# A change to a kernel

A Trainium2 kernel in raw Bass. Each change is traced through the code before it is run; then its result is given, and at the end why.

## The inputs

From the reference program:

~~~python
kernel_name = 'mk_adaln_d1_jaxref_r4_47b42b'
~~~

The reference program's inputs, by name, type and shape:

~~~text
L0_attn_input_: float32 [4, 512, 512]
L0_attn_in_proj_w: float32 [3136, 512]
L0_attn_conv1d_weight: float32 [2048, 1, 4]
L0_attn_conv1d_bias: float32 [2048]
L0_attn_z_bias: float32 [1024]
L0_attn_D: float32 [64]
L0_attn_out_proj_w: float32 [512, 1024]
L0_ffn_weight: float32 [512, 512]
L0_ffn_bias: float32 [512]
L0_c: float32 [4, 512]
L0_wmod: float32 [512, 3072]
~~~

## The kernel

This version passes the check below. Parts that the changes do not touch are left out, as marked.

~~~python
from contextlib import ExitStack
import concourse.bass as bass
from concourse import mybir
F32 = mybir.dt.float32
F32R = mybir.dt.float32r
ALU = mybir.AluOpType
ACT = mybir.ActivationFunctionType
P = 128
NB, L, D = 4, 512, 512
DI, NG, NS, NH = 1024, 8, 64, 64
HD = DI // NH
HG = NH // NG
KC = D // P
Q = 64
NC = L // Q
GP = NG // 2
U_TOK = 2 * Q
UPS = L // U_TOK
STEPS = GP * NB
NU = STEPS * UPS
NT = 6
KS = 4
BIG = 16384.0
DT_MAX = 87.0
EPS = 1e-5
R_NEG, R_POS, R_ALL = 64, 80, 84
class Step:
    def __init__(self, gp, b):
        self.gp, self.b = gp, b
    def n(self, per_step, off):
        return self.gp * (4 * per_step) + (per_step * self.b + off)
    def next(self):
        return Step(self.gp, self.b + 1) if self.b < 3 else Step(self.gp + 1, 0)
    def prev(self):
        return Step(self.gp, self.b - 1) if self.b else Step(self.gp - 1, 3)
    @property
    def par(self):
        return self.b % 2
def wait(eng, sem, count):
    if not isinstance(count, int) or count > 0:
        eng.wait_ge(sem, count)
class Shared:
    pass
def overlaid(nc, ctx, name, shape):
    with nc.sbuf_tensor(name, shape, F32R) as early:
        pass
    late = ctx.enter_context(nc.sbuf_tensor(name + "_place", shape, F32))
    return early, late
def adaln_kernel(nc, x, w_in, conv_w, conv_b, z_bias, d_skip, w_out, w_ffn, b_ffn, cond, w_mod, out):
    with ExitStack() as ctx:
        s = Shared()
        def sb(name, shape, dt=F32):
            return ctx.enter_context(nc.sbuf_tensor(name, shape, dt))
        s.bank = [ctx.enter_context(nc.psum_tensor(f"bank{i}", [P, 512], F32)) for i in range(6)]
        s.pair = ctx.enter_context(nc.psum_tensor("pair", [P, 2, 512], F32))
        s.bank += [s.pair[:, 0, :], s.pair[:, 1, :]]
        s.ident = sb("ident", [P, P])
# ... lines 58 to 69 left out
        s.d_y = [ctx.enter_context(nc.semaphore(f"d_y{t}")) for t in range(4)]
        s.d_x = [ctx.enter_context(nc.semaphore(f"d_x{t}")) for t in range(4)]
        s.y_d = nc.dram_tensor("y_scratch", (NG * P, NB * L), F32).ap()
        s.ea_d = nc.dram_tensor("ea_scratch", (NB * NH, L), F32).ap()
        s.dd_d = nc.dram_tensor("dd_scratch", (NB * NH, L), F32).ap()
        s.a_d = nc.dram_tensor("a_scratch", (2, NB * NH, L), F32).ap()
        s.na_d = nc.dram_tensor("na_scratch", (2, NB * NH, L), F32).ap()
        s.cd_d = nc.dram_tensor("cd_scratch", (NH, NB * NC), F32).ap()
        s.g_d = nc.dram_tensor("gate_scratch", (2, NB, D), F32).ap()
        with ExitStack() as main_ctx:
            def sbm(name, shape, dt=F32):
                return main_ctx.enter_context(nc.sbuf_tensor(name, shape, dt))
# ... lines 82 to 89 left out
def tile_rows(gp, t):
    if t < 2:
        return (2 * gp + t) * P
    if t < 4:
        return gp * P + (DI if t == 2 else DI + NG * NS)
    return (2 * gp + t - 4) * P + DI + 2 * NG * NS
def prologue(nc, s, x, w_in, conv_w, conv_b, z_bias, d_skip, cond, w_mod):
    with ExitStack() as ctx:
        def sb(name, shape, dt=F32):
            return ctx.enter_context(nc.sbuf_tensor("p_" + name, shape, dt))
        def sem(name):
            return ctx.enter_context(nc.semaphore("p_" + name))
# ... lines 102 to 111 left out
        rows, rabs, rsg = sb("rows", [NB, 2, D]), sb("rabs", [NB, 2, D]), sb("rsg", [NB, 2, D])
# ... lines 113 to 115 left out
        R_, E_, DEN, SV, TT_, PL, DT, TMP = [sb(f"a{i}", [P, 2, L]) for i in range(8)]
# ... lines 117 to 131 left out
        N_SMALL = 10 + 2
        A_SUM, A_END, A_LO, A_DD = 17, 18, 19, 21
        B_HI, B_EA, B_CD, B_WE, B_NEG = 1, 2, 3, 4, 5
        SEC = [1, 0, 4, 3, 2, 5]
        MOD, DTB, GATE, WB, WE = (s.bank[6], s.bank[2]), s.bank[0:2], s.bank[3:5], s.bank[5:7], (s.bank[7], s.bank[0])
# ... lines 137 to 141 left out
            def load_x(i):
                if i >= 4:
                    sp.wait_ge(ln_n, i - 3)
                sp.dma_start(xt[:, i % 4, :], xv[i]).then_inc(d_x[i % 4], 16)
            def load_section(n):
                if n >= 2:
                    sp.wait_ge(mod_pe, n - 1)
                sp.dma_start(wm[:, n % 2, :, :], wmv[:, :, SEC[n] * D:(SEC[n] + 1) * D]).then_inc(d_wm[n % 2], 16)
            def load_weights(t):
                if t >= 2:
                    sp.wait_ge(wt_pe, 2 * (t - 2) + 2)
                sp.dma_start(wraw[:, t % 2, :], w_in[tile_rows(0, t):tile_rows(0, t) + P, :]).then_inc(d_w[t % 2], 16)
# ... lines 154 to 190 left out
        def _(pool):
# ... lines 192 to 201 left out
            def low_part(n):
                b, k = n // KC, n % KC
                pool.wait_ge(h_act, n + 1)
                pool.tensor_tensor(s.h_lo[:, b, k, :], hf[:, n % 2, :], s.h_hi[:, b, k, :].bitcast(F32),
                                   ALU.subtract).then_inc(h_lo[0], 1)
# ... lines 207 to 253 left out
            def negate(pb):
                pool.wait_ge(a_act[pb], B_CD)
                pool.wait_ge(a_v[pb], A_LO)
                pool.tensor_scalar(PL[:, pb, :], SV[:, pb, :], -1.0, None, ALU.mult).then_inc(a_pool[pb], 1)
            def weights(n):
                t, w = n // 2, slice(2 * (n % 2), 2 * (n % 2) + 2)
                pool.wait_ge(w_act, n + 1)
                pool.tensor_tensor(s.w_lo[:, t, w, :], wst[:, n % 2, :].rearrange("p (k r) -> p k r", k=2),
                                   s.w_hi[:, t, w, :].bitcast(F32), ALU.subtract).then_inc(w_pool, 1)
# ... lines 263 to 269 left out
        def _(dve):
            dve.wait_ge(d_c, 16)
            dve.wait_ge(th_ready, 1)
            dve.scalar_tensor_tensor(out=sc4, in0=th4, scalar=1.0, in1=c4,
                                     op0=ALU.add, op1=ALU.mult).then_inc(sc_ready, 1)
            dve.wait_ge(sct_pe, 1)
            dve.tensor_scalar(scT[:, :, :], s.bank[4][:, 0:KC * NB].rearrange("p (k b) -> p k b", k=KC),
                              0.5, None, ALU.mult).then_inc(sct_ready, 1)
            def modulation(n):
                dve.wait_ge(mod_pe, n // 2 * 2 + 2)
                dve.tensor_scalar(s.mod_t[:, n, :, :],
                                  MOD[n // 2][:, n * KC * NB:(n + 1) * KC * NB].rearrange("p (k b) -> p k b", k=KC),
                                  1.0 - n % 2, None, ALU.add).then_inc(mod_ready, 1)
            def statistics(i):
                dve.wait_ge(d_x[i % 4], 16 * (i // 4 + 1))
                dve.bn_stats(st[:, i % 2, :], xt[:, i % 4, :]).then_inc(ln_bn, 1)
                dve.wait_ge(ln_bn, i + 1)
                if i >= 2:
                    dve.wait_ge(ln_rs, i - 1)
                    dve.wait_ge(ln_n, i - 1)
                dve.bn_aggr(mv[:, i % 2, :], st[:, i % 2, :]).then_inc(ln_st, 1)
            def normalize(i):
                dve.wait_ge(ln_rs, i + 1)
                if i >= 2:
                    dve.wait_ge(t_pe, i - 1)
                dve.tensor_scalar(xn[:, i % 2, :], xt[:, i % 4, :], mv[:, i % 2, 0:1], rstd[:, i % 2, 1:2],
                                  ALU.subtract, ALU.mult).then_inc(ln_n, 1)
            def low_part(n):
                b, k = n // KC, n % KC
                dve.wait_ge(h_act, n + 1)
                dve.tensor_tensor(s.h_lo[:, b, k, :], hf[:, n % 2, :], s.h_hi[:, b, k, :].bitcast(F32),
                                  ALU.subtract).then_inc(h_lo[1], 1)
# ... lines 302 to 315 left out
            dve.wait_ge(d_small, 16 * N_SMALL)
            dve.tensor_scalar(s.gpc[:, :, :], s.gpc[:, :, :], 0.5, None, ALU.mult).then_inc(gpc_half, 1)
            done = [0, 0]
            def link(pb, ins):
                done[pb] += 1
                ins.then_inc(a_v[pb], 1)
            def linked(pb):
                dve.wait_ge(a_v[pb], done[pb])
            def half_of(pb):
                return (t[:, pb, :] for t in (R_, E_, DEN, SV, TT_, PL, DT, TMP))
# ... lines 326 to 392 left out
            dve.wait_ge(gate_v, 2)
            dve.tensor_scalar(rsg[:, :, :], rsg[:, :, :], -1.0, None, ALU.add).then_inc(gate_v, 1)
            dve.tensor_scalar(rabs[:, :, :], rabs[:, :, :], 0.25, None, ALU.max).then_inc(gate_v, 1)
            dve.wait_ge(gate_v, 4)
            for n in range(2):
                dve.tensor_tensor(rows[:, n, :], rsg[:, n, :], rabs[:, n, :], ALU.mult).then_inc(gate_ready, 1)
        @block.scalar
        def _(act):
# ... lines 401 to 418 left out
            act.activation(wa_hi[:, :, 64:128], s.bank[5][:, 0:KC * NH].rearrange("p (k h) -> p k h", k=KC),
                           ACT.Copy).then_inc(wa_act, 1)
            act.wait_ge(mod_ready, 2)
            def make_h(n):
                b, k = n // KC, n % KC
                act.wait_ge(t_pe, 4 * b + 4)
                scale, bias = s.mod_t[:, 0, k, b:b + 1], s.mod_t[:, 1, k, b:b + 1]
                act.activation(s.h_hi[:, b, k, :], s.bank[4 * (b % 2) + k][:, :], ACT.Identity, scale=scale, bias=bias).then_inc(h_hi, 1)
                if n >= 2:
                    act.wait_ge(h_lo[n % 2], n // 2)
                act.activation(hf[:, n % 2, :], s.bank[4 * (b % 2) + k][:, :], ACT.Identity, scale=scale, bias=bias).then_inc(h_act, 1)
            def softplus_inputs(pb):
                act.wait_ge(a_v[pb], 1)
                act.activation(E_[:, pb, :], DTB[pb][:, :], ACT.Abs).then_inc(a_exp[pb], 1)
                act.wait_ge(a_exp[pb], 1)
                act.activation(E_[:, pb, :], E_[:, pb, :], ACT.Exp, scale=-1.0).then_inc(a_exp[pb], 1)
            def decays(pb):
                act.wait_ge(a_v[pb], A_SUM)
                act.activation(E_[:, pb, :].bitcast(F32R), PL[:, pb, :], ACT.Copy).then_inc(a_act[pb], 1)
                act.activation(TT_[:, pb, :], PL[:, pb, :], ACT.Exp).then_inc(a_act[pb], 1)
                act.activation(cde[:, pb, :], PL[:, pb, :].rearrange("p (c q) -> p c q", q=Q)[:, :, Q - 1], ACT.Exp)\
                   .then_inc(a_act[pb], 1)
                act.wait_ge(a_v[pb], A_END)
                act.activation(TMP[:, pb, :], TMP[:, pb, :], ACT.Exp).then_inc(a_act[pb], 1)
                act.wait_ge(a_act[pb], B_HI)
                act.activation(R_[:, pb, :], E_[:, pb, :], ACT.Copy, scale=-1.0).then_inc(a_act[pb], 1)
            def end_decays(pb):
                act.wait_ge(we_pe, pb + 1)
                for i in range(UPS):
                    act.activation(s.wend[:, :, 2 * pb:2 * pb + 2, i, :],
                                   WE[pb][:, i * P:(i + 1) * P].rearrange("p (q g h) -> p g q h", q=2, g=GP),
                                   ACT.Copy).then_inc(we_ev, 1)
            def weights(n):
                t, hh = n // 2, n % 2
                act.wait_ge(wt_pe, n + 1)
                act.activation(s.w_hi[:, t, 2 * hh:2 * hh + 2, :],
                               WB[hh][:, 0:2 * P].rearrange("p (k r) -> p k r", k=2), ACT.Copy)
                if n >= 2:
                    act.wait_ge(w_pool, n - 1)
                act.activation(wst[:, hh, :], WB[hh][:, 0:2 * P], ACT.Copy).then_inc(w_act, 1)
            for n in range(16):
                make_h(n)
# ... lines 461 to 463 left out
            for i in range(2):
                act.activation(s.R[:, i, :, :].rearrange("p q n -> p (q n)"), stage[:, :], ACT.Copy).then_inc(kcopy, 1)
                act.activation(s.Lm[:, i, :, :].rearrange("p q n -> p (q n)"), lstage[:, :], ACT.Copy).then_inc(kcopy, 1)
            for n in range(2 * NT):
                weights(n)
# ... lines 469 to 482 left out
            def section(n):
                pe.wait_ge(d_wm[n % 2], 16 * (n // 2 + 1))
                if n >= 2:
                    pe.wait_ge(mod_ready, 2)
                for m in range(KC):
                    for k in range(KC):
                        ins = pe.matmul(MOD[n // 2][:, (n * KC + m) * NB:(n * KC + m + 1) * NB],
                                        wm[:, n % 2, k, m * P:(m + 1) * P], scT[:, k, :],
                                        start=(k == 0), stop=(k == KC - 1))
                ins.then_inc(mod_pe, 1)
            def turn(i):
                b = i // 4
                pe.wait_ge(ln_n, i + 1)
                if i == 4:
                    pe.wait_ge(mod_ready, 2)
                    pe.wait_ge(wa_dve, 1)
                if b >= 2 and i % 4 == 0:
                    pe.wait_ge(h_act, 4 * (b - 1))
                for k in range(KC):
                    ins = pe.transpose(s.bank[4 * (b % 2) + k][:, (i % 4) * P:(i % 4 + 1) * P], xn[:, i % 2, k * P:(k + 1) * P],
                                       s.ident[:, :])
                ins.then_inc(t_pe, 1)
# ... lines 505 to 517 left out
            def end_decays(pb):
                pe.wait_ge(a_act[pb], B_WE)
                for i in range(UPS):
                    ins = pe.transpose(WE[pb][:, i * P:(i + 1) * P], TMP[:, pb, i * P:(i + 1) * P], s.ident[:, :])
                ins.then_inc(we_pe, 1)
# ... lines 523 to 574 left out
TILES, PART_AT, TILE_END = tile_order()
TILE_NO = {nt: k for k, nt in enumerate(TILES)}
CONVS = [sum(t < 4 for _, t in TILES[:k]) for k in range(len(TILES) + 1)]
CONV_LAG = {0: 1, 1: 2, 2: 1, 3: 2}
TANH_LAG = {0: 3, 1: 4, 2: 3, 3: 4, 4: 2, 5: 2}
SILU_LAG = {0: 4, 1: 4, 2: 4, 3: 5, 4: 2, 5: 3}
def due(slot, lag):
    return [k for k, end in TILE_END.items() if TILES[k][1] in lag and end + lag[TILES[k][1]] == slot + 8]
W_ORDER = [0, 1, 2, 3, 5, 4]
W_AT = {16 + 15: 0, 32: 1, 35: 2, 36: 3, 39: 4, 40: 5, 43: 6, 44: 7, 59: 8, 60: 9, 63: 10, 64: 11}
def piece_at(slot):
    gp, r = slot // 64, slot % 64
    if r == 0 and gp > 0:
        return (gp - 1) * 12 + 11
    if r in W_AT and gp < GP - 1:
        return gp * 12 + W_AT[r]
    return None
def main_part(nc, s, x, w_in, w_out, w_ffn):
    with ExitStack() as ctx:
        def sb(name, shape, dt=F32):
            return ctx.enter_context(nc.sbuf_tensor("m_" + name, shape, dt))
        def sem(name):
            return ctx.enter_context(nc.semaphore("m_" + name))
        wraw = sb("wraw", [P, 2, D])
        wst = sb("wst", [P, 2, 2 * P])
        cd = sb("cd", [P, GP, HG, NB * NC])
        cv = sb("cv", [P, 3, L])
        xs, gate = sb("xs", [P, 2, 2, L]), sb("gate", [P, 2, L])
        Bt = sb("Bt", [P, 2, L])
        Ct = sb("Ct", [P, 2, 2, L])
        ea, dd = sb("ea", [P, 2, 2, L]), sb("dd", [P, 2, L])
        M = sb("M", [P, 2, 2, HG * Q])
        Xp = sb("Xp", [P, 2, 2 * HG, 32])
        Xw = sb("Xw", [P, 2, HG * HD])
        BTs = sb("BTs", [P, P])
        S, S1 = sb("S", [P, 4, HG * HD]), sb("S1", [P, 2, HG * HD])
        y1 = sb("y1", [P, 2, 2, L])
        t1 = sb("t1", [P, 2, L])
        A, DB, XT, GB, YS = s.bank[0:3], s.bank[3], s.bank[4], s.bank[5], s.pair
        cd_ready, zeroed = sem("cd_ready"), sem("zeroed")
        rl_ready, ea_ready, wraw_ready = ([sem(f"{n}{i}") for i in range(2)] for n in ("rl_ready", "ea_ready", "wraw_ready"))
        dd_ready = sem("dd_ready")
        in_done, lin_done, tap_done, conv_done, tanh_done, silu_done = (
            sem(n) for n in ("in_done", "lin_done", "tap_done", "conv_done", "tanh_done", "silu_done"))
        d_done, exp_done, xt_done, xp_done, xw_done, bt_done, bt_read, g_done, m_done = (
            sem(n) for n in ("d_done", "exp_done", "xt_done", "xp_done", "xw_done", "bt_done", "bt_read", "g_done", "m_done"))
# ... lines 621 to 624 left out
        NOUT, NW = 8, 12
        TW_AT = {62: (0, 1, 2, 3), 63: (4, 5, 6, 7)}
# ... lines 627 to 633 left out
        LAST = STEPS - 1
        def tok(u):
            return slice((u % UPS) * U_TOK, (u % UPS + 1) * U_TOK)
        def chunk(u, c):
            first = (u % UPS) * U_TOK + c * Q
            return slice(first, first + Q)
        def n_new(u, c):
            return (u // UPS) * (NC - 1) + min(2 * (u % UPS) + c + 1, NC - 1)
        @block.sync
        def _(sp):
# ... lines 644 to 652 left out
            def load_decays(u):
                gp, b = u // (NB * UPS), u // UPS % NB
                for c in range(2):
                    first = R_POS + 2 * c
                    sp.dma_start(s.R[first:first + 2, u % 2, :, :].bitcast(F32).rearrange("r q (h s) -> r (q h) s", s=Q),
                                 a_v[:, b, gp, :, chunk(u, c)]).then_inc(rl_ready[u % 2], 16)
                for r in range(2):
                    first = R_NEG + HG * r
                    sp.dma_start(s.Lm[first:first + HG, u % 2, :, :].bitcast(F32),
                                 na_v[r, b, gp, :, :, tok(u)]).then_inc(rl_ready[u % 2], 16)
            def load_scales(n):
                for q in range(2):
                    for_heads = ea_v[n % NB, n // NB, q].unsqueeze(1).broadcast_to([HG, HD, L])
                    sp.dma_start(ea[:, n % 2, q, :], for_heads).then_inc(ea_ready[n % 2], 16)
            def load_skips(n):
                wait(sp, t1_done, 2 * n)
                for q in range(2):
                    for_heads = dd_v[n % NB, n // NB, q].unsqueeze(1).broadcast_to([HG, HD, L])
                    sp.dma_start(dd[:, q, :], for_heads).then_inc(dd_ready, 16)
            def load_weights(gp, i):
                t = W_ORDER[i]
                src = w_x[gp, t] if t < 2 else w_bc[t - 2, gp] if t < 4 else w_z[gp, t - 4]
                if gp > 1 or i >= 2:
                    sp.wait_ge(w_pe, (gp - 1) * 12 + 2 * (i - 2) + 2)
                sp.dma_start(wraw[:, i % 2, :], src).then_inc(wraw_ready[i % 2], 16)
            def store(n):
                sp.wait_ge(y_out, 2 * n + 2)
                sp.dma_start(y_v[n // NB][:, :, n % NB * L:(n % NB + 1) * L], t1[:, :, :]).then_inc(y_stored, 16)
            for q in range(2):
                sp.dma_start(cd[64 * q:64 * q + 64, :, :, :],
                             cd_v[q].unsqueeze(0).broadcast_to([NS, GP, HG, NB * NC])).then_inc(cd_ready, 16)
            load_decays(0)
            load_decays(1)
# ... lines 686 to 723 left out
        def _(pe):
            def project(k, part):
                n, t = TILES[k]
                if part == 0:
                    if n % NB == 0 and n >= NB:
                        pe.wait_ge(w_lo_done, (n // NB - 1) * 12 + 2 * W_ORDER.index(t) + 2)
                    wait(pe, silu_done, k - 2)
                for m in range(6 * part, 6 * part + 6):
                    kc, w, h = m // 3, (s.w_hi, s.w_hi, s.w_lo)[m % 3], (s.h_hi, s.h_lo, s.h_hi)[m % 3]
                    ins = pe.matmul(A[k % 3][:, :], w[:, t, kc, :], h[:, n % NB, kc, :], start=(m == 0), stop=(m == 11))
                if part == 1:
                    ins.then_inc(in_done, 1)
            def decay(u, q):
                if q == 0:
                    pe.wait_ge(rl_ready[u % 2], 64 * (u // 2 + 1))
                wait(pe, exp_done, 2 * u + q)
                pe.matmul(DB[:, :], s.Lm[:, u % 2, q, :], s.R[:, u % 2, q, :], start=True, stop=True).then_inc(d_done, 1)
            def turn_x(u):
                n = u // UPS
                if u % UPS == 0:
                    pe.wait_ge(silu_done, TILE_NO[n, 1] + 1)
                wait(pe, xp_done, u)
                for q in range(2):
                    ins = pe.transpose(XT[:, q * P:(q + 1) * P], xs[:, n % 2, q, tok(u)], s.ident[:, :])
                ins.then_inc(xt_done, 1)
            def turn_b(u):
                n = u // UPS
                if u % UPS == 0:
                    pe.wait_ge(silu_done, TILE_NO[n, 2] + 1)
                wait(pe, m_done, 2 * u)
                wait(pe, bt_read, u)
                pe.transpose(GB[:, P:2 * P], Bt[:, n % 2, tok(u)], s.ident[:, :]).then_inc(bt_done, 1)
            def offdiagonal(u):
                n = u // UPS
                wait(pe, y1_done, u)
                pe.wait_ge(s_new, n_new(u, 1))
                for c in range(2):
                    if u % UPS == 0 and c == 0:
                        continue
                    ins = pe.matmul(YS[:, c, P:2 * P], S[:, (2 * u + c - 1) % 4, :], Ct[:, n % 2, :, chunk(u, c)],
                                    start=True, stop=True)
                ins.then_inc(yo_done, 1)
            def states(u):
                if u > 0:
                    pe.wait_ge(s_new, n_new(u - 1, 1))
                pe.wait_ge(xw_done, u + 1)
                pe.wait_ge(bt_read, u + 1)
                for m in range(4):
                    for c in range(2 if u % UPS < UPS - 1 else 1):
                        half = slice(64 * c, 64 * c + 64)
                        ins = pe.matmul(YS[32 * m:32 * m + 32, c, 256:384], BTs[half, 32 * m:32 * m + 32], Xw[half, m // 2, :],
                                        start=True, stop=True)
                ins.then_inc(st_done, 1)
            def diagonal(u):
                pe.wait_ge(m_done, 2 * u + 2)
                pe.wait_ge(xp_done, u + 1)
                for q in range(2):
                    for e in range(2):
                        for j in range(4):
                            for c in range(2):
                                half, h = slice(64 * c, 64 * c + 64), 2 * j + e
                                ins = pe.matmul(YS[32 * j:32 * j + 32, c, q * Q:(q + 1) * Q], Xp[half, u % 2, HG * q + h, :],
                                                M[half, u % 2, q, h * Q:(h + 1) * Q], start=(e == 0), stop=(e == 1))
                ins.then_inc(yd_done, 1)
            def gram(u):
                n = u // UPS
                if u % UPS == 0:
                    pe.wait_ge(silu_done, TILE_NO[n, 3] + 1)
                pe.wait_ge(bt_read, u + 1)
                for m in range(4):
                    first = (u % UPS) * U_TOK + 32 * m
                    ins = pe.matmul(GB[32 * m:32 * m + 32, 0:P], Bt[:, n % 2, first:first + 32], Ct[:, n % 2, :, chunk(u, m // 2)],
                                    start=True, stop=True)
                ins.then_inc(g_done, 1)
            def weights(i):
                gp, t, half = i // 12, i % 12 // 2, i % 2
                if half == 0:
                    pe.wait_ge(wraw_ready[t % 2], gp * 48 + 16 * (t // 2 + 1))
                wait(pe, w_copied, i)
                for k in range(2):
                    ins = pe.transpose(XT[:, k * P:(k + 1) * P], wraw[:, t % 2, (2 * half + k) * P:(2 * half + k + 1) * P],
                                       s.ident[:, :])
                ins.then_inc(w_pe, 1)
            def tail_weights(n):
                r, hh = (n // 2, n % 2) if n < NOUT else (n - NOUT, 0)
                pe.wait_ge(raw_ready[r if n < NOUT else 4 + r], 16)
                if n < 2:
                    pe.wait_ge(silu_done, len(TILES))
                else:
                    pe.wait_ge(tw_dve, n - 1)
                for k in range(4):
                    src = raw_out[r][:, hh, k * P:(k + 1) * P] if n < NOUT else raw_lin[r][:, k, :]
                    ins = pe.transpose(A[n % 2][:, k * P:(k + 1) * P], src, s.ident[:, :])
                ins.then_inc(tw_pe, 1)
# ... lines 818 to 861 left out
        def _(act):
            def linear(k):
                n, t = TILES[k]
                gp, o = n // NB, t * (KS + 1)
                act.wait_ge(in_done, k + 1)
                wait(act, silu_done, k - 2)
                scale, bias = (s.gpc[:, gp, o + KS - 1:o + KS], s.gpc[:, gp, o + KS:o + KS + 1]) if t < 4 else (0.5, s.gpc[:, gp, 16 + t:17 + t])
                act.activation(cv[:, k % 3, :], A[k % 3][:, :], ACT.Identity, scale=scale, bias=bias).then_inc(lin_done, 1)
            def tanh(k):
                if TILES[k][1] < 4:
                    act.wait_ge(conv_done, CONVS[k + 1])
                else:
                    act.wait_ge(lin_done, k + 1)
                act.activation(A[k % 3][:, :], cv[:, k % 3, :], ACT.Tanh).then_inc(tanh_done, 1)
            def exponent(u, q):
                act.wait_ge(d_done, 2 * u + q + 1)
                wait(act, yd_done, u - 1)
                act.activation(M[:, u % 2, q, :], DB[:, :], ACT.Exp).then_inc(exp_done, 1)
            def spread(u):
                act.wait_ge(xt_done, u + 1)
                wait(act, yd_done, u - 1)
                wait(act, xw_done, u - 1)
                out = Xp[:, u % 2, :, :].rearrange("p (j e) (m d) -> p j (e m) d", e=2, d=HD)[:, :, 0:4:3, :]
                act.activation(out, XT[:, 0:2 * P].rearrange("p (j e d) -> p j e d", e=2, d=HD), ACT.Copy).then_inc(xp_done, 1)
            def copy_b(u):
                act.wait_ge(bt_done, u + 1)
                wait(act, st_done, u)
                act.activation(BTs[:, :], GB[:, P:2 * P], ACT.Copy).then_inc(bt_read, 1)
            def weights(i):
                t, half = W_ORDER[i % 12 // 2], i % 2
                act.wait_ge(w_pe, i + 1)
                wait(act, w_lo_done, i - 1)
                act.activation(s.w_hi[:, t, 2 * half:2 * half + 2, :], XT[:, 0:256].rearrange("p (k r) -> p k r", k=2), ACT.Copy)
                act.activation(wst[:, half, :], XT[:, 0:256], ACT.Copy).then_inc(w_copied, 1)
            def tail_weights(n):
                act.wait_ge(tw_pe, n + 1)
                src = A[n % 2][:, :].rearrange("p (k e) -> p k e", k=4)
                if n < NOUT:
                    r, hh = n // 2, n % 2
                    act.activation(s.h_hi[:, hh, :, r * P:(r + 1) * P], src, ACT.Copy).then_inc(tw_act, 1)
                else:
                    r = n - NOUT
                    act.activation(s.absw[:, :, r * P:(r + 1) * P], src, ACT.Abs).then_inc(tw_act, 1)
# ... lines 905 to 934 left out
        def _(dve):
            def convolve(k):
                t = TILES[k][1]
                gp = TILES[k][0] // NB
                dve.wait_ge(lin_done, k + 1)
                for tap in range(KS - 2, -1, -1):
                    lag, o = KS - 1 - tap, t * (KS + 1) + tap
                    if lag > 1:
                        dve.wait_ge(tap_done, 2 * CONVS[k] + lag - 1)
                    ins = dve.scalar_tensor_tensor(out=cv[:, k % 3, lag:], in0=A[k % 3][:, 0:L - lag],
                                                   scalar=s.gpc[:, gp, o:o + 1], in1=cv[:, k % 3, lag:],
                                                   op0=ALU.mult, op1=ALU.add)
                    ins.then_inc(conv_done if tap == 0 else tap_done, 1)
            def silu(k):
                n, t = TILES[k]
                dve.wait_ge(tanh_done, k + 1)
                if t < 2 and n >= 2:
                    dve.wait_ge(xt_done, UPS * (n - 1))
                    dve.wait_ge(t1_done, 2 * n - 2)
                if t == 2 and n >= 2:
                    dve.wait_ge(g_done, UPS * (n - 1))
                if t == 3 and n >= 2:
                    dve.wait_ge(yo_done, UPS * (n - 1))
                if t >= 4:
                    wait(dve, y_out, 2 * n)
                if t == 3:
                    for q in range(2):
                        rows = slice(64 * q, 64 * q + 64)
                        ins = dve.scalar_tensor_tensor(out=Ct[rows, n % 2, q, :], in0=A[k % 3][rows, :], scalar=1.0,
                                                       in1=cv[rows, k % 3, :], op0=ALU.add, op1=ALU.mult)
                    ins.then_inc(silu_done, 1)
                    return
                dst = (xs[:, n % 2, 0, :], xs[:, n % 2, 1, :], Bt[:, n % 2, :], None, gate[:, 0, :], gate[:, 1, :])[t]
                dve.scalar_tensor_tensor(out=dst, in0=A[k % 3][:, :], scalar=1.0, in1=cv[:, k % 3, :],
                                         op0=ALU.add, op1=ALU.mult).then_inc(silu_done, 1)
            def mix(u, q):
                dve.wait_ge(exp_done, 2 * u + q + 1)
                dve.wait_ge(g_done, u + 1)
                m = M[:, u % 2, q, :].rearrange("p (h s) -> p h s", s=Q)
                g = GB[:, q * Q:(q + 1) * Q].unsqueeze(1).broadcast_to([P, HG, Q])
                dve.tensor_tensor(m, m, g, ALU.mult).then_inc(m_done, 1)
            def collect(u):
                n, i = u // UPS, u % UPS
                dve.wait_ge(yd_done, u + 1)
                dve.wait_ge(yo_done, u + 1)
                first = 1 if i == 0 else 0
                dst, scale = (v[:, n % 2, :, tok(u)].rearrange("p q (c s) -> p c q s", c=2) for v in (y1, ea))
                own, off = (YS[:, :, k * P:(k + 1) * P].rearrange("p c (q s) -> p c q s", q=2) for k in range(2))
                if i == 0:
                    dve.wait_ge(ea_ready[n % 2], 32 * (n // 2 + 1))
                    wait(dve, y_out, 2 * n - 2)
                    dve.tensor_copy(dst[:, 0, :, :], own[:, 0, :, :])
                dve.tensor_tensor(dst[:, first:, :, :], off[:, first:, :, :], scale[:, first:, :, :], ALU.mult).then_inc(yo_scaled, 1)
                dve.wait_ge(yo_scaled, u + 1)
                dve.tensor_tensor(dst[:, first:, :, :], own[:, first:, :, :], dst[:, first:, :, :], ALU.add).then_inc(y1_done, 1)
            def update(u, c):
                n, w, m = u // UPS, 2 * (u % UPS) + c, 2 * u + c
                if w == NC - 1:
                    return
                dve.wait_ge(st_done, u + 1)
                wait(dve, yd_done, u)
                added = YS[:, c, 256:384]
                if w == 0:
                    dve.tensor_copy(S[:, m % 4, :], added).then_inc(s_new, 1)
                    return
                dve.wait_ge(s_part, n * (NC - 2) + w)
                dve.tensor_tensor(S[:, m % 4, :], S1[:, c, :], added, ALU.add).then_inc(s_new, 1)
            def tail_weights(n):
                dve.wait_ge(tw_act, n + 1)
                if n < NOUT:
                    r, hh = n // 2, n % 2
                    dve.tensor_tensor(s.h_hi[:, 2 + hh, :, r * P:(r + 1) * P],
                                      A[n % 2][:, :].rearrange("p (k e) -> p k e", k=4),
                                      s.h_hi[:, hh, :, r * P:(r + 1) * P].bitcast(F32), ALU.subtract).then_inc(tw_dve, 1)
                    return
                r = n - NOUT
                if r:
                    dve.wait_ge(tw_dve, n)
                dve.tensor_scalar(sgt, A[n % 2][:, :].rearrange("p (k e) -> p k e", k=4), 0.0, 2.0,
                                  ALU.is_ge, ALU.mult).then_inc(tw_half, 1)
                dve.wait_ge(tw_half, r + 1)
                dve.tensor_scalar(s.sign[:, :, r * P:(r + 1) * P], sgt, -1.0, None, ALU.add).then_inc(tw_dve, 1)
            dve.memset(Ct[:, :, :, :], 0.0)
            dve.memset(Xp[:, :, :, :], 0.0).then_inc(zeroed, 1)
            dve.wait_ge(zeroed, 1)
            convolve(0)
            convolve(1)
            silu(0)
            convolve(2)
            silu(1)
            convolve(3)
            silu(2)
            silu(3)
            for v in range(-2, NU):
                for sl in range(4):
# ... lines 1030 to 1044 left out
            for n in range(8, NW):
                tail_weights(n)
            dve.wait_ge(y1_done, NU)
            dve.wait_ge(t1_done, 2 * STEPS)
            dve.tensor_tensor(t1[:, :, :], t1[:, :, :], y1[:, LAST % 2, :, :], ALU.add).then_inc(t2_done, 2)
            dve.wait_ge(t2_done, 2 * STEPS)
            dve.wait_ge(silu_done, len(TILES))
            dve.tensor_tensor(t1[:, :, :], t1[:, :, :], gate[:, :, :], ALU.mult).then_inc(y_out, 2)
            dve.wait_ge(al_pe, 1)
            dve.tensor_scalar(s.alpha, A[0][:, :], 1.0 / D, None, ALU.mult).then_inc(al_done, 1)
        @block.gpsimd
        def _(pool):
            def weigh(u):
                n, i = u // UPS, u % UPS
                pool.wait_ge(xp_done, u + 1)
                wait(pool, st_done, u)
                src = Xp[:, u % 2, :, :].rearrange("p (j e) (m d) -> p j (e m) d", e=2, d=HD)[:, :, 0:4:3, :]
                w = s.wend[:, n // NB, n % NB, i, :].rearrange("p (j e) -> p j e", e=2).unsqueeze(3).broadcast_to([P, HG, 2, HD])
                pool.tensor_tensor(Xw[:, :, :].rearrange("p q (j e d) -> p (q j) e d", e=2, d=HD), src, w, ALU.mult).then_inc(xw_done, 1)
            def fade(u, c):
                n, b, gp = u // UPS, u // UPS % NB, u // (UPS * NB)
                w, m = 2 * (u % UPS) + c, 2 * u + c
                if w == 0 or w == NC - 1:
                    return
                pool.wait_ge(s_new, n * (NC - 1) + w)
                pool.tensor_tensor(S1[:, c, :].rearrange("p (h d) -> p h d", h=HG),
                                   S[:, (m - 1) % 4, :].rearrange("p (h d) -> p h d", h=HG),
                                   cd[:, gp, :, b * NC + w].unsqueeze(2).broadcast_to([P, HG, HD]), ALU.mult).then_inc(s_part, 1)
            def skip(n, q):
                if q == 0:
                    pool.wait_ge(silu_done, TILE_NO[n, 1] + 1)
                    pool.wait_ge(dd_ready, 32 * (n + 1))
                    wait(pool, y_stored, 16 * n)
                pool.tensor_tensor(t1[:, q, :], xs[:, n % 2, q, :], dd[:, q, :], ALU.mult).then_inc(t1_done, 1)
            def sum_up(n, q):
                if q == 0:
                    pool.wait_ge(y1_done, UPS * (n + 1))
                    pool.wait_ge(t1_done, 2 * n + 2)
                pool.tensor_tensor(t1[:, q, :], t1[:, q, :], y1[:, n % 2, q, :], ALU.add).then_inc(t2_done, 1)
            def gate_out(n, q):
                if q == 0:
                    pool.wait_ge(silu_done, TILE_NO[n, 4] + 1)
                pool.wait_ge(t2_done, 2 * n + q + 1)
                pool.tensor_tensor(t1[:, q, :], t1[:, q, :], gate[:, q, :], ALU.mult).then_inc(y_out, 1)
            def split(i):
                t, half = W_ORDER[i % 12 // 2], i % 2
                pool.wait_ge(w_copied, i + 1)
                pool.tensor_tensor(s.w_lo[:, t, 2 * half:2 * half + 2, :], wst[:, half, :].rearrange("p (k r) -> p k r", k=2),
                                   s.w_hi[:, t, 2 * half:2 * half + 2, :].bitcast(F32), ALU.subtract).then_inc(w_lo_done, 1)
# ... lines 1094 to 1118 left out
def load_tail_y(nc, s, sp, b, t):
    y_v = s.y_d.rearrange("(k p) (b t n) -> b t p k n", p=P, b=NB, t=L // P)
    sp.dma_start(s.yt[t].rearrange("p a (k n) -> p (a k) n", n=P), y_v[b, t]).then_inc(s.d_y[t], 16)
def load_tail_x(nc, s, sp, x, b, t):
    x_v = x.rearrange("b (t p) d -> b t p d", p=P)
    sp.dma_start(s.xt[t], x_v[b, t]).then_inc(s.d_x[t], 16)
def tail_part(nc, s, x, b_ffn, out):
    with ExitStack() as ctx:
        def sb(name, shape, dt=F32):
            return ctx.enter_context(nc.sbuf_tensor("t_" + name, shape, dt))
        def sem(name):
            return ctx.enter_context(nc.semaphore("t_" + name))
        KI, TT = DI // P, L // P
# ... lines 1132 to 1142 left out
        OB, TB, FB = s.bank[0:2], s.bank[2:4], s.bank[4:6]
        d_out = [sem(f"d_out{i}") for i in range(2)]
        d_g, konst = sem("d_g"), sem("konst")
        g_done = sem("g_done")
# ... lines 1147 to 1152 left out
        def run(eng, step):
            for b in range(NB):
                for t in range(TT):
                    step(Step(b, t))
        def is_last(st):
            return isinstance(st.gp, int) and st.gp == NB - 1 and st.b == TT - 1
        def yt_v(t):
            return s.yt[t].rearrange("p a (k n) -> p (a k) n", n=P)
        def gates_of(st):
            return 2 if isinstance(st.gp, int) and st.gp == 0 else 2 * NB
        def two_more(st):
            return not (isinstance(st.gp, int) and st.gp == NB - 1 and st.b >= TT - 2)
        def two_back(st):
            return not (isinstance(st.gp, int) and st.gp == 0 and st.b < 2)
        def is_first(st):
            return isinstance(st.gp, int) and st.gp == 0 and st.b == 0
# ... lines 1169 to 1171 left out
            def load(st):
                load_tail_y(nc, s, sp, st.gp, st.b)
                load_tail_x(nc, s, sp, x, st.gp, st.b)
            def store(st):
                sp.wait_ge(o_done, st.n(1, 1))
                sp.dma_start(o_v[st.gp, st.b], o[:, st.b % 2, :]).then_inc(d_out[st.b % 2], 16)
            def step(st):
                if not (isinstance(st.gp, int) and st.gp == NB - 1):
                    sp.wait_ge(ylo_done, st.n(1, 1))
                    sp.wait_ge(x2_done, st.n(1, 1))
                    load(Step(st.gp + 1, st.b))
                if not is_first(st):
                    store(st.prev())
# ... lines 1185 to 1189 left out
        def _(act):
            for b in range(NB):
                act.dma_start(ga[:, b, :], s.g_d[0, b:b + 1, :].broadcast_to([P, D])).then_inc(d_g, 16)
                act.dma_start(gb[:, b, :], s.g_d[1, b:b + 1, :].broadcast_to([P, D])).then_inc(d_g, 16)
            act.dma_start(bias[:, :], b_ffn.rearrange("(o n) -> o n", o=1).broadcast_to([P, D])).then_inc(d_g, 16)
            def split(st):
                act.wait_ge(s.d_y[st.b], st.gp * 16 + 16)
                wait(act, op_done, st.n(1, -1))
                act.activation(y_hi[:, st.b % 2, :, :], yt_v(st.b), ACT.Copy).then_inc(yhi_done, 1)
            def normalize(st):
                act.wait_ge(rs_done, st.n(1, 1))
                wait(act, tr_done, st.n(1, -1))
                act.activation(xn[:, st.b % 2, :], x2[:, st.b, :], ACT.Identity, scale=rstd[:, st.b % 2, 1:2],
                               bias=rstd[:, st.b % 2, 2:3]).then_inc(xn_done, 1)
# ... lines 1204 to 1224 left out
        def _(pool):
            pool.memset(half[:, :], -0.5).then_inc(konst, 1)
            pool.memset(eps[:, :], EPS).then_inc(konst, 1)
            def split(st):
                pool.wait_ge(yhi_done, st.n(1, 1))
                pool.tensor_tensor(y_lo[:, st.b % 2, :, :], yt_v(st.b), y_hi[:, st.b % 2, :, :].bitcast(F32),
                                   ALU.subtract).then_inc(ylo_done, 1)
            def scale_gates(b):
                pool.tensor_tensor(gsc[:, b, :], gb[:, b, :], s.alpha, ALU.mult).then_inc(g_done, 1)
                pool.tensor_tensor(gbias[:, b, :], gb[:, b, :], bias[:, :], ALU.mult).then_inc(g_done, 1)
            def step(st):
                pool.wait_ge(st_done, st.n(1, 1))
                pool.tensor_tensor(rstd[:, st.b % 2, 0:1], mv[:, st.b % 2, 1:2], eps[:, :], ALU.add).then_inc(eps_done, 1)
                pool.wait_ge(eps_done, st.n(1, 1))
                pool.tensor_tensor(rstd[:, st.b % 2, 1:2], rstd[:, st.b % 2, 0:1], half[:, :], ALU.pow).then_inc(pw_done, 1)
# ... lines 1240 to 1242 left out
                if two_more(st):
                    split(st.next().next())
                pool.wait_ge(g_done, gates_of(st))
                pool.wait_ge(x2_done, st.n(1, 1))
                wait(pool, o_done, st.n(1, -1))
                pool.tensor_tensor(f1[:, st.b % 2, :], x2[:, st.b, :], gbias[:, st.gp, :], ALU.add).then_inc(res_done, 1)
                if isinstance(st.gp, int) and st.gp == 0 and st.b < NB - 1:
                    scale_gates(st.b + 1)
# ... lines 1251 to 1257 left out
        def _(dve):
            def residual(st):
# ... lines 1260 to 1264 left out
                wait(dve, res_done, st.n(1, -3))
                dve.tensor_tensor(x2[:, st.b, :], att[:, st.b % 2, :], s.xt[st.b], ALU.add).then_inc(x2_done, 1)
                dve.wait_ge(x2_done, st.n(1, 1))
                dve.bn_stats(st_[:, st.b % 2, :], x2[:, st.b, :]).then_inc(bn_done, 1)
                dve.wait_ge(g_done, 2)
                dve.wait_ge(bn_done, st.n(1, 1))
                wait(dve, rs_done, st.n(1, -1))
                dve.bn_aggr(mv[:, st.b % 2, :], st_[:, st.b % 2, :]).then_inc(st_done, 1)
            def split(st):
                dve.wait_ge(hf_done, st.n(1, 1))
                wait(dve, ffn_done, st.n(1, -1))
                dve.wait_ge(hhi_done, st.n(1, 1))
                dve.tensor_tensor(h_lo[:, st.b % 2, :, :], hf[:, st.b % 2, :, :], h_hi[:, st.b % 2, :, :].bitcast(F32),
                                  ALU.subtract).then_inc(hlo_done, 1)
            def finish(st):
                dve.wait_ge(g_done, gates_of(st))
                dve.wait_ge(ffn_done, st.n(1, 1))
                if st.b >= 2:
                    dve.wait_ge(d_out[st.b % 2], st.gp * 32 + 16)
                elif not (isinstance(st.gp, int) and st.gp == 0):
                    dve.wait_ge(d_out[st.b % 2], st.gp * 32)
                dve.tensor_tensor(o[:, st.b % 2, :], FB[st.b % 2][:, :], gsc[:, st.gp, :], ALU.mult).then_inc(f1_done, 1)
                dve.wait_ge(f1_done, st.n(1, 1))
                dve.wait_ge(res_done, st.n(1, 1))
                dve.tensor_tensor(o[:, st.b % 2, :], o[:, st.b % 2, :], f1[:, st.b % 2, :], ALU.add).then_inc(o_done, 1)
            def step(st):
                residual(st)
                if two_back(st):
                    finish(st.prev().prev())
                if not is_first(st):
                    split(st.prev())
# ... lines 1296 to 1302 left out
            def project(st):
                pe.wait_ge(ylo_done, st.n(1, 1))
                wait(pe, gated, st.n(1, -1))
                i = st.b % 2
                for k in range(KI):
                    for n, (y, w) in enumerate(((y_hi, s.wo_hi), (y_lo, s.wo_hi), (y_hi, s.wo_lo))):
                        ins = pe.matmul(OB[i][:, :], y[:, i, k, :], w[k], start=(k == 0 and n == 0),
                                        stop=(k == KI - 1 and n == 2))
                ins.then_inc(op_done, 1)
            def turn(st):
                i = st.b % 2
                pe.wait_ge(xn_done, st.n(1, 1))
                wait(pe, hf_done, st.n(1, -1))
                for k in range(KC):
                    ins = pe.transpose(TB[i][:, k * P:(k + 1) * P], xn[:, i, k * P:(k + 1) * P], s.ident[:, :])
                ins.then_inc(tr_done, 1)
            def linear(st):
                i = st.b % 2
                pe.wait_ge(hlo_done, st.n(1, 1))
                wait(pe, f1_done, st.n(1, -1))
                for k in range(KC):
                    for n, h in enumerate((h_hi, h_lo)):
                        ins = pe.matmul(FB[i][:, :], h[:, i, k, :], s.sign[:, k, :], start=(k == 0 and n == 0),
                                        stop=(k == KC - 1 and n == 1))
                ins.then_inc(ffn_done, 1)
            def step(st):
                if not is_last(st):
                    project(st.next())
                turn(st)
                if not is_first(st):
                    linear(st.prev())
# ... lines 1334 to 1336 left out
_INS = ['L0_attn_input_', 'L0_attn_in_proj_w', 'L0_attn_conv1d_weight', 'L0_attn_conv1d_bias', 'L0_attn_z_bias',
        'L0_attn_D', 'L0_attn_out_proj_w', 'L0_ffn_weight', 'L0_ffn_bias', 'L0_c', 'L0_wmod']
_OUTS = [((NB, L, D), 'float32')]
def kernel(**inputs):
# ... lines 1341 to 1346 left out
    for name in _INS:
        a = _np.ascontiguousarray(inputs[name])
        arrays[f"in_{name}_dram"] = a
        args[name] = nc.dram_tensor(f"in_{name}_dram", a.shape, _mybir.dt.from_np(a.dtype), kind="ExternalInput").ap()
    for i, (shape, dtype) in enumerate(_OUTS):
        dt = _mybir.dt.from_np(_np.dtype(dtype))
        out = nc.dram_tensor(f"out_{i}_dram", shape, dt, kind="ExternalOutput").ap()
# ... lines 1354 to 1360 left out
~~~

## The check

Each version is built for the chip and then run in the instruction-level simulator with its race detector on. The run must end, and the outputs must be finite and agree with the reference within bounds. A version can fail by a data race, a semaphore race, a deadlock, NaN or inf, wrong values, a read of memory that it has not written, or a refusal by the build. The simulator fills memory that was never written with NaN and refuses most reads of bytes that still belong to an earlier tile. The race detector takes semaphore waits and drains, with what follows from them, as order. Queue order serves between TensorE's matmuls and transposes, except in the row-tile case below; on another engine it does not order a compute instruction's write after an earlier compute instruction's read, whatever the distance. It also counts as data races, when nothing orders them, two engines on one PSUM bank and 32-partition quadrant, reads included; two matmuls from different row tiles of one tiling mode into one bank and quadrant; and two Pool instructions in which different Q7 cores both read or both write the same 16 partitions, the cores being counted from each operand's start partition. A wait on an engine's compute instruction covers its earlier compute instructions. Most reads of SBUF or PSUM bytes last written under another tensor's name are refused, padding included.

## Change 1, to the kernel above

~~~diff
--- before.py
+++ after.py
@@ -601,7 +601,7 @@
         cv = sb("cv", [P, 3, L])
         xs, gate = sb("xs", [P, 2, 2, L]), sb("gate", [P, 2, L])
         Bt = sb("Bt", [P, 2, L])
-        Ct = sb("Ct", [P, 2, 2, L])
+        Ct = sb("Ct", [P, 2, L])
         ea, dd = sb("ea", [P, 2, 2, L]), sb("dd", [P, 2, L])
         M = sb("M", [P, 2, 2, HG * Q])
         Xp = sb("Xp", [P, 2, 2 * HG, 32])
@@ -750,18 +750,21 @@
                 n = u // UPS
                 if u % UPS == 0:
                     pe.wait_ge(silu_done, TILE_NO[n, 2] + 1)
-                wait(pe, m_done, 2 * u)
                 wait(pe, bt_read, u)
-                pe.transpose(GB[:, P:2 * P], Bt[:, n % 2, tok(u)], s.ident[:, :]).then_inc(bt_done, 1)
+                pe.transpose(GB[:, 0:P], Bt[:, n % 2, tok(u)], s.ident[:, :]).then_inc(bt_done, 1)
             def offdiagonal(u):
                 n = u // UPS
                 wait(pe, y1_done, u)
                 pe.wait_ge(s_new, n_new(u, 1))
+                pe.wait_ge(m_done, 2 * u + 2)
                 for c in range(2):
                     if u % UPS == 0 and c == 0:
                         continue
-                    ins = pe.matmul(YS[:, c, P:2 * P], S[:, (2 * u + c - 1) % 4, :], Ct[:, n % 2, :, chunk(u, c)],
-                                    start=True, stop=True)
+                    for j in range(4):
+                        for q in range(2):
+                            group, strip = slice(64 * q, 64 * q + 64), slice(32 * j, 32 * j + 32)
+                            ins = pe.matmul(YS[strip, q, P + Q * c:P + Q * c + Q], S[group, (2 * u + c - 1) % 4, strip],
+                                            Ct[group, n % 2, chunk(u, c)], start=True, stop=True)
                 ins.then_inc(yo_done, 1)
             def states(u):
                 if u > 0:
@@ -792,8 +795,10 @@
                 pe.wait_ge(bt_read, u + 1)
                 for m in range(4):
                     first = (u % UPS) * U_TOK + 32 * m
-                    ins = pe.matmul(GB[32 * m:32 * m + 32, 0:P], Bt[:, n % 2, first:first + 32], Ct[:, n % 2, :, chunk(u, m // 2)],
-                                    start=True, stop=True)
+                    for q in range(2):
+                        group = slice(64 * q, 64 * q + 64)
+                        ins = pe.matmul(YS[32 * m:32 * m + 32, q, 384:384 + Q], Bt[group, n % 2, first:first + 32],
+                                        Ct[group, n % 2, chunk(u, m // 2)], start=True, stop=True)
                 ins.then_inc(g_done, 1)
             def weights(i):
                 gp, t, half = i // 12, i % 12 // 2, i % 2
@@ -886,7 +891,7 @@
             def copy_b(u):
                 act.wait_ge(bt_done, u + 1)
                 wait(act, st_done, u)
-                act.activation(BTs[:, :], GB[:, P:2 * P], ACT.Copy).then_inc(bt_read, 1)
+                act.activation(BTs[:, :], GB[:, 0:P], ACT.Copy).then_inc(bt_read, 1)
             def weights(i):
                 t, half = W_ORDER[i % 12 // 2], i % 2
                 act.wait_ge(w_pe, i + 1)
@@ -957,21 +962,14 @@
                     dve.wait_ge(yo_done, UPS * (n - 1))
                 if t >= 4:
                     wait(dve, y_out, 2 * n)
-                if t == 3:
-                    for q in range(2):
-                        rows = slice(64 * q, 64 * q + 64)
-                        ins = dve.scalar_tensor_tensor(out=Ct[rows, n % 2, q, :], in0=A[k % 3][rows, :], scalar=1.0,
-                                                       in1=cv[rows, k % 3, :], op0=ALU.add, op1=ALU.mult)
-                    ins.then_inc(silu_done, 1)
-                    return
-                dst = (xs[:, n % 2, 0, :], xs[:, n % 2, 1, :], Bt[:, n % 2, :], None, gate[:, 0, :], gate[:, 1, :])[t]
+                dst = (xs[:, n % 2, 0, :], xs[:, n % 2, 1, :], Bt[:, n % 2, :], Ct[:, n % 2, :], gate[:, 0, :], gate[:, 1, :])[t]
                 dve.scalar_tensor_tensor(out=dst, in0=A[k % 3][:, :], scalar=1.0, in1=cv[:, k % 3, :],
                                          op0=ALU.add, op1=ALU.mult).then_inc(silu_done, 1)
             def mix(u, q):
                 dve.wait_ge(exp_done, 2 * u + q + 1)
                 dve.wait_ge(g_done, u + 1)
                 m = M[:, u % 2, q, :].rearrange("p (h s) -> p h s", s=Q)
-                g = GB[:, q * Q:(q + 1) * Q].unsqueeze(1).broadcast_to([P, HG, Q])
+                g = YS[:, q, 384:384 + Q].unsqueeze(1).broadcast_to([P, HG, Q])
                 dve.tensor_tensor(m, m, g, ALU.mult).then_inc(m_done, 1)
             def collect(u):
                 n, i = u // UPS, u % UPS
@@ -979,7 +977,8 @@
                 dve.wait_ge(yo_done, u + 1)
                 first = 1 if i == 0 else 0
                 dst, scale = (v[:, n % 2, :, tok(u)].rearrange("p q (c s) -> p c q s", c=2) for v in (y1, ea))
-                own, off = (YS[:, :, k * P:(k + 1) * P].rearrange("p c (q s) -> p c q s", q=2) for k in range(2))
+                own = YS[:, :, 0:P].rearrange("p c (q s) -> p c q s", q=2)
+                off = YS[:, :, P:2 * P].rearrange("p q (c s) -> p c q s", c=2)
                 if i == 0:
                     dve.wait_ge(ea_ready[n % 2], 32 * (n // 2 + 1))
                     wait(dve, y_out, 2 * n - 2)
@@ -1014,7 +1013,6 @@
                                   ALU.is_ge, ALU.mult).then_inc(tw_half, 1)
                 dve.wait_ge(tw_half, r + 1)
                 dve.tensor_scalar(s.sign[:, :, r * P:(r + 1) * P], sgt, -1.0, None, ALU.add).then_inc(tw_dve, 1)
-            dve.memset(Ct[:, :, :, :], 0.0)
             dve.memset(Xp[:, :, :, :], 0.0).then_inc(zeroed, 1)
             dve.wait_ge(zeroed, 1)
             convolve(0)
~~~

### Trace

1. Hunks in order.
- `Ct` becomes [P, 2, L], half its former bytes.
- `turn_b` loses `wait(pe, m_done, 2 * u)` and writes `GB[:, 0:P]` (bank 5).
- `offdiagonal` gains `pe.wait_ge(m_done, 2 * u + 2)`. It splits into strips j and groups q, with K=64 and M=32, writing `YS[strip, q, 128+64c : 192+64c]`.
- `gram` leaves bank 5 for `YS[32m.., q, 384:448]` (banks 6 and 7).
- `copy_b` reads `GB[:, 0:P]`.
- `silu` for t=3 becomes one DVE instruction on all partitions.
- `mix` reads `YS[:, q, 384:448]`.
- `collect` takes `off` with bank = q and column = (c s).
- The memset of `Ct` goes.

2. Is the off-diagonal arithmetic unchanged? Formerly the rows of `Ct[:, n, q, :]` outside group q were zero, so the K=128 sum was the sum over the 64 rows of group q. The new operands `S[group, slot, strip]` and `Ct[group, n % 2, chunk(u, c)]` form that sum directly. The output partition is the S column, and the columns are c*64+s in bank q. `off` as `"p q (c s) -> p c q s"` reads them back in that layout. At i=0 only c=1 is written, and `off[:, first:]` with first=1 reads only that. The values agree.

3. Is gram's arithmetic unchanged? For m=0..3 and q=0..1, out partition 32m+r is token `first + r`, and the columns are the 64 tokens of `chunk(u, m // 2)`. `mix` reads [P, 64] for its q, broadcast over eight heads. This is the old block in a new place. The product's second input is in PSUM and M is in SBUF, so there is one PSUM tensor input, which is legal for VectorE.

4. Are operands and row tiles legal? Groups start at 0 or 64 and strips at 0, 32, 64, 96; `states` already uses that form. Row tile q writes bank 6+q in `gram` and `offdiagonal`. Row tile c writes bank 6+c in `states` and `diagonal`. Rows 0-63 thus always go to bank 6 and rows 64-127 to bank 7, so two row tiles never meet in one bank.

5. Can a `start=True` erase a partial sum? The Trainium skill's PSUM page says such a matmul clears the written bits over its bank and quadrants, not the data. The only open groups are in `diagonal`. Between e=0 and e=1 of one q, bank c and quadrant j receive no other start. `gram` cannot come inside that function, and its finished data at 384:448 survives later clears. No wrong sum follows.

6. `Ct` lifetime. `silu` t=3 for n>=2 waits `yo_done >= 4(n-1)`. `offdiagonal(u)` now waits for `mix(u)`, which waits on `g_done >= u+1`, so `gram` of that u has also read. Readers wait `silu_done` for tile (n, 3), directly in `gram` and transitively in `offdiagonal`. All 128 partitions are now written before use, so the removed memset leaves no unwritten byte.

7. The removed wait in `turn_b`. Bank 5 now holds only the B transpose in the printed main part. Its reader is `copy_b(u-1)`, and `wait(pe, bt_read, u)` remains. Bank 5 is closed. However, that m_done wait also held back `gram(u)`, which follows through `bt_read`, until `mix(u-1)` had read. That protection now rests on `offdiagonal(u-1)`, if it is issued before `gram(u)`.

8. Who accesses banks 6 and 7 now? TensorE: `offdiagonal`, `states`, `diagonal`, `gram`. DVE: `collect`, `update`, and newly `mix`. All cover all four quadrants, so any unordered overlap of the two engines is a bank conflict, even on different columns. The waits of the old code imply a burst: `offdiagonal(u-1)` waits `y1_done` u-1 and `s_new` through `update(u-1)`; then `states(u)` and `diagonal(u-1)`; then DVE reads in `collect(u-1)` (`yd_done` u, `yo_done` u) and `update(u)` (`st_done` u+1, `yd_done` u).

9. Does `mix(u-1)` stay clear of the burst's start? The new `m_done >= 2u` in `offdiagonal(u-1)` closes that. For u=6 it is m_done >= 12, the two mixes of u=0..5.

10. Is `gram(u)` held off the DVE reads? Its waits are `silu_done` (at u%4==0 only) and `bt_read >= u+1`. `copy_b(u)` depends on `bt_done` u+1 and `st_done` u, that is `states(u-1)`. None of these names `y1_done` or `s_new` for `collect(u-1)` or `update(u)`. Take u=6: if `gram(6)` comes after `diagonal(5)` on PE, `collect(5)` is released by yd_done=6 and reads `YS[:, :, 0:128]` in both banks, while `gram(6)` writes columns 384:448 of the same banks and quadrants. `update(6)` likewise reads 256:384. No printed wait orders them.

11. The other placement puts `gram(u)` before `diagonal(u-1)`. Then `mix(u)` reads the banks on g_done = u+1 and `exp_done`. `exponent(u)` waits `d_done` 2u+q+1 and `yd_done` only u-1, and `diagonal(u-1)` waits `m_done` 2u, not `mix(u)`. This is safe only if DVE issues `mix(u)` after `collect(u-1)` or `update(u)`, whose waits on `yd_done` u would block the queue, or if `decay(u)` follows `diagonal(u-1)`.

12. Deadlock? `offdiagonal(u)` needs `gram(u)` and `decay(u, 1)` earlier on PE, and `mix(u)` earlier on DVE than anything waiting for `yo_done` u+1. `collect(u)` already needs `diagonal(u)`, which needs the same m_done. `offdiagonal(u)` also needs `update(u)`, hence `states(u)`. A cycle would need `gram(u)` issued after `offdiagonal(u)`.

13. The issue order on PE and DVE is partly left out (the loops that call these functions). The diff has no hunk there, so `gram` keeps the place chosen when it wrote bank 5 and needed no ordering against readers of `YS`. The functions are defined in the order `offdiagonal`, `states`, `diagonal`, `gram`, whose first three match the burst; this hints that `gram` follows `diagonal`, though it proves nothing.

14. Weighing: arithmetic, layouts, row tiles and `Ct` hold. The riskiest access is `gram(u)` writing banks 6 and 7 with no wait on `collect(u-1)` or `update(u)`. A pass needs `gram` inside the burst and `mix(u)` behind `diagonal(u-1)`. A PSUM bank conflict is forecast as the likelier result, with deadlock a distant second.

Verdict before the run: it fails with a data race (chance of passing: 40 in 100).

### Result

The version failed with a data race.

~~~text
PsumBankConflict: PSUM bank conflict (core 0): DVE READ(pair) and the earlier PE WRITE(pair) both use PSUM bank 6, partitions 0-31, and nothing orders them: the earlier instruction is PE instruction #304 and engine DVE is only synchronized with PE instructions through #303.
Prior Instruction I-1621 :  PE Matmult wait:S[m_bt_read]>=1 out=[dt.float32@pair_set+384:[[1024, 32], [1, 64]]] in=[dt.float32@m_Ct_set:[[1024, 64], [1, 64]], dt.float32@m_Bt_set:[[1024, 64], [1, 32]]] start_tensor_calc=True stop_tensor_calc=True tile_size=(64, 32) tile_position=(0, 0) 
Current Instruction I-9709 : DVE TensorCopy wait:S[m_st_done]>=1 out=[dt.float32@m_S_set:[[512, 128], [1, 128]]] in=[dt.float32@pair_set+256:[[1024, 128], [1, 128]]]  update:S[m_s_new]++1
~~~

## Trying a fix

Step 10 found this: the PE write at `pair+384` is `gram(0)`, #304; the DVE read at `pair+256` is `update(0, 0)`, whose `st_done` wait covers #303 only. DVE needs `g_done` there and in `collect`; `mix` needs `yd_done` against step 11's placement.

~~~diff
--- before.py
+++ after.py
@@ -969,4 +969,5 @@
                 dve.wait_ge(exp_done, 2 * u + q + 1)
                 dve.wait_ge(g_done, u + 1)
+                wait(dve, yd_done, u)
                 m = M[:, u % 2, q, :].rearrange("p (h s) -> p h s", s=Q)
                 g = YS[:, q, 384:384 + Q].unsqueeze(1).broadcast_to([P, HG, Q])
@@ -976,4 +977,5 @@
                 dve.wait_ge(yd_done, u + 1)
                 dve.wait_ge(yo_done, u + 1)
+                dve.wait_ge(g_done, min(u + 2, NU))
                 first = 1 if i == 0 else 0
                 dst, scale = (v[:, n % 2, :, tok(u)].rearrange("p q (c s) -> p c q s", c=2) for v in (y1, ea))
@@ -992,4 +994,5 @@
                     return
                 dve.wait_ge(st_done, u + 1)
+                dve.wait_ge(g_done, u + 1)
                 wait(dve, yd_done, u)
                 added = YS[:, c, 256:384]
~~~

`update(u)` and `collect(u-1)` now start only after `gram(u)`, and `mix(u)` only after `diagonal(u-1)`. Later TensorE writes wait for these reads through `y1_done`, `s_new` and `m_done`. The main risk is deadlock at a step's first u, if DVE issues the `silu` of C behind a reader that now waits for `gram`; the loops are left out. A hidden conflict from another placement of `gram` is the smaller risk. Chance of passing: 77 in 100.

The patched version passed the check.

The pass confirms the wait in `update` for the reported pair: a cure by real order, in the simulator, as no chip ran the patched version. That `collect` needs `g_done` and `mix` needs `yd_done` is a guess at the left-out loops; neither wait was run alone, and nothing shows either to be necessary. The patch gives up any overlap of these DVE steps with `gram` or `diagonal` and keeps the whole change.

## Why change 1 failed

The check's rule decides: two engines on one PSUM bank and 32-partition quadrant need an order between them, whatever columns they use. Before the change `gram` wrote bank 5 while `update` read banks 6 and 7, so `update` needed no wait on it.

A chip could be harmed: the Trainium skill's PSUM page says a TensorE write beside a VectorE read in one bank and quadrant raises `PSUM_COLLISION`, disjoint columns included, and colliding readers mostly get wrong data.

The trace in hindsight. Step 10 decided it: "`update(6)` likewise reads 256:384. No printed wait orders them." The run met that pair at u=0.

Step 12 is false in "A cycle would need `gram(u)` issued after `offdiagonal(u)`": `m_done` 2u+2 also needs `exp_done` 2u+2, so `decay(u, 1)` behind `offdiagonal(u)` would close one too.

Step 5's "The only open groups are in `diagonal`" holds for banks 6 and 7 alone: `project` keeps a group open from m=0 to m=11 in one of banks 0 to 2. No start in banks 5 to 7 clears its bits, so the step's conclusion stands.

Step 8 lists `yd_done` u for `update(u)` without the first trip, where `wait(dve, yd_done, u)` emits nothing because the helper drops a count of 0. Step 11 leaves out the same trip: with `gram(u)` before `diagonal(u-1)`, `update(0, 0)` still has no wait that covers a `gram(0)` issued after `states(0)`.

Steps 10, 11 and 13 rest on a left-out PE order; step 13's definition order is a guess. The failing run shows that `st_done` 1 does not cover `gram(0)`. Neither run settles where `gram(u)` stands against `diagonal(u-1)`, so the `collect` pair of step 10 and the `mix` pair of step 11 stay unproven, though both are ordered in the patched version.

To carry over. When a matmul's output moves into a PSUM bank that another engine reads or writes, list every access of that engine to the same bank and quadrant, whatever its columns. Check that something orders each one against the matmul, on every trip, the first included, where a helper such as `wait` drops a count of 0.
